# A change to a kernel

A Trainium2 kernel in raw Bass. Each change is traced through the code before it is run; then its result is given, and at the end why.

## The inputs

From the reference program:

~~~python
kernel_name = 'mk_recurrent_d4_jaxref_r8_51d1ce'
~~~

The reference program's inputs, by name, type and shape:

~~~text
L0_attn_x: float32 [16, 256, 128]
L0_attn_mask: bool [256, 256]
L0_attn_Wq: float32 [128, 128]
L0_attn_Wk: float32 [128, 128]
L0_attn_Wv: float32 [128, 128]
L0_attn_Wout: float32 [128, 128]
L0_ffn_Win: float32 [128, 64]
L0_ffn_bin_: float32 [64]
L0_ffn_W1: float32 [64, 16]
L0_ffn_b1: float32 [64, 16]
L0_ffn_W2: float32 [64, 16]
L0_ffn_b2: float32 [64]
L0_ffn_Wout: float32 [64, 128]
L0_ffn_bout: float32 [128]
L1_attn_W_q: float32 [128, 128]
L1_attn_b_q: float32 [128]
L1_attn_W_k: float32 [128, 128]
L1_attn_b_k: float32 [128]
L1_attn_W_v: float32 [128, 128]
L1_attn_b_v: float32 [128]
L1_attn_W_o: float32 [128, 128]
L1_attn_b_o: float32 [128]
L1_ffn_Ws: float32 [8, 128]
L1_ffn_bs: float32 [8]
L1_ffn_W1: float32 [8, 128, 128]
L1_ffn_b1: float32 [8, 128]
L1_ffn_W2: float32 [8, 128, 128]
L1_ffn_b2: float32 [8, 128]
L2_attn_ln_g: float32 [128]
L2_attn_ln_b: float32 [128]
L2_attn_W_in: float32 [128, 512]
L2_attn_conv_w: float32 [256, 1, 4]
L2_attn_conv_b: float32 [256]
L2_attn_W_xp: float32 [256, 40]
L2_attn_W_dt: float32 [8, 256]
L2_attn_dt_bias: float32 [256]
L2_attn_A_log: float32 [256, 16]
L2_attn_D_skip: float32 [256]
L2_attn_W_out: float32 [256, 128]
L2_ffn_Wr: float32 [128, 16]
L2_ffn_br: float32 [16]
L2_ffn_W1: float32 [16, 128, 512]
L2_ffn_b1: float32 [16, 512]
L2_ffn_W2: float32 [16, 512, 128]
L2_ffn_b2: float32 [16, 128]
L3_attn_Wq: float32 [128, 128]
L3_attn_bq: float32 [128]
L3_attn_Wk: float32 [128, 128]
L3_attn_bk: float32 [128]
L3_attn_Wv: float32 [128, 128]
L3_attn_bv: float32 [128]
L3_attn_Wg: float32 [128, 1]
L3_attn_bg: float32 [1]
L3_ffn_wqkv: float32 [2, 128, 1536]
L3_ffn_q_scale: float32 [2, 64]
L3_ffn_k_scale: float32 [2, 64]
L3_ffn_wo: float32 [2, 512, 128]
L3_ffn_ln_g: float32 [2, 128]
L3_ffn_ln_b: float32 [2, 128]
L3_ffn_w1: float32 [2, 128, 682]
L3_ffn_b1: float32 [2, 682]
L3_ffn_w2: float32 [2, 341, 128]
L3_ffn_b2: float32 [2, 128]
~~~

## The kernel

This version passes the check below. Parts that the changes do not touch are left out, as marked.

~~~python
import concourse.bass as bass
from concourse import mybir
from contextlib import ExitStack
from collections import namedtuple
import numpy as np
F32 = mybir.dt.float32
BF16 = mybir.dt.bfloat16
ALU = mybir.AluOpType
ACT = mybir.ActivationFunctionType
AX = mybir.AxisListType
D = 128
SEQ = 256
NB = 2
T = NB * SEQ
TT = T // 128
# ... lines 16 to 20 left out
DEPTH, LH, LD, WIN = 2, 8, 64, 64
# ... lines 22 to 27 left out
PEN_SCALE = 1.0e16
# ... lines 29 to 37 left out
CONSTS = [("ident", 128), ("mean", 128), ("ones", 128), ("before", 128), ("sumsel", 128), ("bd8", 128), ("bd64", 128),
          ("unpad", 4 * 128), ("decrow", SEQ), ("dectok", 2), ("rank8", E1), ("rank16", E2),
          ("dist", 2 * SEQ), ("qcos", SEQ), ("qsin", SEQ), ("kcos", SEQ), ("ksin", SEQ), ("rot", 128),
# ... lines 41 to 55 left out
class Link:
    def __init__(self, eng, sem):
        self.eng, self.sem, self.n = eng, sem, 0
    def __call__(self, ins):
        self.n += 1
        ins.then_inc(self.sem, 1)
        self.eng.wait_ge(self.sem, self.n)
        return ins
# ... lines 64 to 79 left out
LINKS = "act_link dve_link pool_link "
# ... lines 81 to 84 left out
def ln_scalar(nc, act, s, c, PB, link, n=0):
# ... lines 86 to 88 left out
    link(nc.scalar.activation(c.lnr[:], PB[:, 1, :], ACT.Ln, bias=c.eps))
    nc.scalar.activation(c.lnr[:], c.lnr[:], ACT.Exp, scale=-0.5).then_inc(s.ln_rstd, 1)
def ln_vector(nc, dve, s, c, src, dst, PB, link, n=0):
# ... lines 92 to 96 left out
    link(nc.vector.scalar_tensor_tensor(out=c.lnt[:], in0=PB[:, 1, :], scalar=c.eps, in1=c.lnt[:], op0=ALU.add, op1=ALU.mult))
    link(nc.vector.scalar_tensor_tensor(out=c.lnt[:], in0=c.lnt[:], scalar=-3.0, in1=c.lnr[:], op0=ALU.add, op1=ALU.mult))
# ... lines 99 to 101 left out
    link(nc.vector.scalar_tensor_tensor(out=tmp, in0=tmp, scalar=-2.0, in1=recip, op0=ALU.add, op1=ALU.mult))
    return nc.vector.scalar_tensor_tensor(out=dst, in0=num, scalar=-1.0, in1=tmp, op0=ALU.mult, op1=ALU.mult)
def gate_scalar(nc, act, s, c, link):
    link(nc.scalar.activation(c.ga[:], c.Y[:], ACT.Abs))
    link(nc.scalar.activation(c.ga[:], c.ga[:], ACT.Exp, scale=-1.0))
    nc.scalar.activation(c.ga[:], c.ga[:], ACT.Ln, bias=c.one).then_inc(s.gate_log, 1)
# ... lines 108 to 120 left out
UNITS = NH * NB
# ... lines 122 to 134 left out
def turned_on_scalar(m, masked):
    return masked or m % 2 == 1
# ... lines 137 to 139 left out
def att_tensor(nc, pe, s, c, w, b, PB, w_out, fill=None):
# ... lines 141 to 147 left out
        last = nc.tensor.matmul(PB[:, 0, t * 128:(t + 1) * 128], c.XN[:, t * 128:(t + 1) * 128], w.v,
                                start=True, stop=True)
# ... lines 150 to 153 left out
    for i in range(STEPS):
        if i < UNITS and i % 2 == 0:
            if i + 2 > SBANKS:
                pe.wait_ge(s.scores_read, i + 2 - SBANKS)
            for qt in range(2):
                for u in (i, i + 1):
                    g, sq, j = unit(u)
                    q0 = sq * SEQ + qt * 128
                    last = nc.tensor.matmul(PB[:, u % SBANKS, qt * SEQ:(qt + 1) * SEQ], b.QP[32 * j:32 * j + 32, g, q0:q0 + 128],
                                            b.KP[32 * j:32 * j + 32, g, sq * SEQ:(sq + 1) * SEQ], start=True, stop=True)
# ... lines 164 to 175 left out
        if 0 <= m < UNITS and m % 2 == 0:
# ... lines 177 to 180 left out
            for kt in range(2):
                for u in (m, m + 1):
                    g, sq, j = unit(u)
                    last = nc.tensor.matmul(PB[32 * j:32 * j + 32, 7, sq * SEQ:(sq + 1) * SEQ],
                                            b.VT[:, 2 * sq + kt, 4 * g + j, :], b.PT[:, u % BUFS, kt, :],
                                            start=kt == 0, stop=kt == 1, tile_position=(0, 32 * j))
            last.then_inc(s.ctx_ready, 2)
        g = group_at(i, LAG_D)
        if g is not None:
            pe.wait_ge(s.ctx_copied, g + 1)
            if g:
                pe.wait_ge(s.den_taken, g)
            nc.tensor.matmul(PB[:, 6, :], c.sumsel, b.OS[:, g % 2, :], start=True, stop=True).then_inc(s.den_ready, 1)
        if fill and i >= UNITS + LAG_T:
            fill(i - UNITS - LAG_T)
    if fill:
        for k in range(STEPS - UNITS - LAG_T, 9):
            fill(k)
    for g in range(NG):
        pe.wait_ge(s.ctx_scaled, g + 1)
        last = nc.tensor.matmul(PB[:, 0, :], w_out[:, g * 128:(g + 1) * 128], b.Z[:, g, :], start=g == 0, stop=g == NG - 1)
    last.then_inc(s.att_ready, 1)
def copy_queries(nc, act, s, b, PB, bias, masked):
    for g in range(NG):
        act.wait_ge(s.q_ready, g + 1)
        nc.scalar.activation(b.QP[:, g, :], PB[:, g, :], ACT.Identity, scale=float(DH) ** -0.5,
                             bias=bias[:, g:g + 1] if masked else 0.0).then_inc(s.q_copied, 1)
def att_scalar(nc, act, s, c, b, PB, link, masked, fill=None):
    for i in range(STEPS):
        m = i - LAG_P
        if 0 <= m < UNITS and turned_on_scalar(m, masked):
            act.wait_ge(s.probT_ready, m + 1)
            if m >= BUFS:
                act.wait_ge(s.ctx_ready, m - BUFS + 1)
            nc.scalar.activation(b.PT[:, m % BUFS].rearrange("p k q -> p (k q)"), PB[:, SBANKS + m % TBANKS, :],
                                 ACT.Copy).then_inc(turned_done(s, m)[0], 1)
        if i < UNITS:
            act.wait_ge(s.max_taken, i + 1)
            if i >= BUFS:
                act.wait_ge(s.probT_ready, i - BUFS + 1)
            for qt in range(2):
                src = b.TS[:, i % TBUFS, qt, :] if masked else PB[:, i % SBANKS, qt * SEQ:(qt + 1) * SEQ]
                last = nc.scalar.activation(b.PP[:, i % BUFS, qt, :], src, ACT.Exp, scale=-1.0, bias=b.MX[:, i % BUFS, qt:qt + 1])
            last.then_inc(s.exp_done, 1)
        g = group_at(i, LAG_O)
        if g is not None:
            act.wait_ge(s.ctx_ready, GU * (g + 1))
            if g >= 2:
                act.wait_ge(s.ctx_scaled, g - 1)
            nc.scalar.activation(b.OS[:, g % 2, :], PB[:, 7, :], ACT.Copy).then_inc(s.ctx_copied, 1)
        g = group_at(i, LAG_D)
        if g is not None:
            act.wait_ge(s.den_ready, g + 1)
            nc.scalar.activation(b.LG[:], PB[:, 6, :], ACT.Ln).then_inc(s.den_logged, 1)
            act.wait_ge(s.den_logged, g + 1)
            if g >= 2:
                act.wait_ge(s.ctx_scaled, g - 1)
            nc.scalar.activation(b.RG[:, g % 2, :], b.LG[:], ACT.Exp, scale=-1.0).then_inc(s.recip_ready, 1)
            act.wait_ge(s.recip_ready, g + 1)
        if fill and i >= UNITS + LAG_T:
            fill(i - UNITS - LAG_T)
    if fill:
        for k in range(STEPS - UNITS - LAG_T, 9):
            fill(k)
def copy_keys_values(nc, dve, s, w, b, PB, masked):
    for g in range(NG):
        dve.wait_ge(s.k_ready, g + 1)
        if masked:
            nc.vector.tensor_scalar(b.KP[:, g, :], PB[:, 4 + g, :], w.bk[:, g:g + 1], -1.0, ALU.add, ALU.mult).then_inc(s.k_copied, 1)
        else:
            nc.vector.tensor_scalar(b.KP[:, g, :], PB[:, 4 + g, :], -1.0, None, ALU.mult).then_inc(s.k_copied, 1)
    dve.wait_ge(s.zeroed, 1)
    dve.wait_ge(s.v_ready, 1)
    vt = b.VT[:].rearrange("p t h c -> p (t h) c")[:, :, 0:DH]
    vp = PB[:, 0, :].rearrange("p (a c) -> p a c", c=DH)
    if masked:
        for t in range(TT):
            last = nc.vector.tensor_tensor(b.VT[:, t, :, 0:DH], PB[:, 0, t * 128:(t + 1) * 128].rearrange("p (h c) -> p h c", c=DH),
                                           w.bv.rearrange("p (h c) -> p h c", c=DH), ALU.add)
        last.then_inc(s.v_copied, 1)
# ... lines 261 to 268 stand in the diff
            dve.wait_ge(s.probT_ready, m + 1)
            if m >= BUFS:
                dve.wait_ge(s.ctx_ready, m - BUFS + 1)
            nc.vector.tensor_copy(b.PT[:, m % BUFS].rearrange("p k q -> p (k q)"),
                                  PB[:, SBANKS + m % TBANKS, :]).then_inc(turned_done(s, m)[0], 1)
        if i < UNITS:
            g, sq, j = unit(i)
            dve.wait_ge(s.scores_ready, i + 1)
            src = PB[:, i % SBANKS, :].rearrange("p (t k) -> p t k", k=SEQ)
# ... lines 278 to 283 stand in the diff
                src = b.TS[:, i % TBUFS]
            nc.vector.tensor_reduce(b.MX[:, i % BUFS, :], src, AX.X, ALU.min).then_inc(s.max_taken, 1)
        g = group_at(i, LAG_D + 1)
        if g is not None:
            dve.wait_ge(s.recip_ready, g + 1)
# ... lines 289 to 297 stand in the diff
        link(nc.gpsimd.tensor_tensor(b.DT[:], b.DT[:], b.RG[:, g % 2, :], ALU.mult))
        nc.gpsimd.tensor_tensor(b.Z[:, g, :], b.OS[:, g % 2, :], b.DT[:], ALU.mult).then_inc(s.ctx_scaled, 1)
L0_SEMS = LN_SEMS + ATT_SEMS + GATE_SEMS + LINKS + "hid_ready hid_done ffn_ready y_ready "
def layer0(nc, c, w, PB):
    with ExitStack() as ctx:
        s = semaphores(nc, ctx, L0_SEMS)
        s = s._replace(scores_read=s.exp_done)
        b = att_buffers(nc, ctx, "l0", H=[2, T])
        with nc.Block() as block:
            @block.tensor
            def _(pe):
                ln_tensor(nc, pe, s, c, c.X[:], PB)
                def hidden_layer(i):
                    if i > 8:
                        return
                    if i < 8:
                        if i >= 2:
                            pe.wait_ge(s.hid_done, i - 1)
                        else:
                            pe.wait_ge(s.exp_done, UNITS)
                        nc.tensor.matmul(PB[:, 2 + i % 2, :], w.w1[:, i * 128:(i + 1) * 128], c.XN[:],
                                         start=True, stop=True).then_inc(s.hid_ready, 1)
                    if i:
                        pe.wait_ge(s.hid_done, i)
                        nc.tensor.matmul(PB[:, 1, :], w.w2[:, (i - 1) * 128:i * 128], b.H[:, (i - 1) % 2, :],
                                         start=i == 1, stop=i == 8).then_inc(s.ffn_ready, 1)
                att_tensor(nc, pe, s, c, w, b, PB, w.out, hidden_layer)
            @block.scalar
            def _(act):
                link = Link(act, s.act_link)
                act.preload_act_table_set(EXP_LN)
                ln_scalar(nc, act, s, c, PB, link)
                def hidden_layer(i):
                    if i < 8:
                        act.wait_ge(s.hid_ready, i + 1)
                        if i >= 2:
                            act.wait_ge(s.ffn_ready, i - 1)
                        nc.scalar.activation(b.H[:, i % 2, :], PB[:, 2 + i % 2, :], ACT.Relu, bias=w.b1c[:, i:i + 1]).then_inc(s.hid_done, 1)
                copy_queries(nc, act, s, b, PB, None, False)
                att_scalar(nc, act, s, c, b, PB, link, False, hidden_layer)
                act.wait_ge(s.y_ready, 1)
                gate_scalar(nc, act, s, c, link)
            @block.vector
            def _(dve):
                link = Link(dve, s.dve_link)
                ln_vector(nc, dve, s, c, c.X[:], c.XN[:], PB, link).then_inc(s.xn_ready, 1)
                copy_keys_values(nc, dve, s, w, b, PB, False)
                att_vector(nc, dve, s, c, b, PB, link, False)
                dve.wait_ge(s.att_ready, 1)
                dve.wait_ge(s.xn_ready, 1)
                link(nc.vector.tensor_tensor(c.S[:], PB[:, 0, :], c.XN[:], ALU.add))
                dve.wait_ge(s.ffn_ready, 8)
                nc.vector.tensor_scalar(c.Y[:], PB[:, 1, :], w.bout, None, ALU.add).then_inc(s.y_ready, 1)
                dve.wait_ge(s.y_ready, 1)
# ... lines 352 to 358 stand in the diff
           "logits_ready logits_shifted route_exp pmax_ready route_ready pmaxT_ready routeT_ready xp_ready "
           "routeT_copied keep_ready hid_ready hid_done ffn_ready y_ready count_ready count_taken yT_ready saved ")
def layer1(nc, c, w, r, it, x_mid, s_mid, PB):
    with ExitStack() as ctx:
        s = semaphores(nc, ctx, L1_SEMS)
        b = buffers(nc, ctx, "l1", QF=[T], KV=[TT, 257], KM=[NB, 128], KS=[NB, 128], RG=[T], LG=[T], CT=[T], DN=[T],
                    LO=[TT, E1], EX=[TT, E1], OH=[TT, E1], WK=[TT, E1], M1=[TT], SM=[TT], PX=[TT, 128],
                    XP=[T], OT=[T], PEN=[T, BF16], H=[2, T])
        with nc.Block() as block:
            @block.tensor
            def _(pe):
                ln_tensor(nc, pe, s, c, c.X[:], PB)
                pe.wait_ge(s.xn_ready, 1)
                for t in range(TT):
                    last = nc.tensor.matmul(PB[:, 0, t * E1:(t + 1) * E1], c.XN[:, t * 128:(t + 1) * 128], w.s,
                                            start=True, stop=True)
                last.then_inc(s.logits_ready, 1)
                for t in range(TT):
                    last = nc.tensor.matmul(PB[:, 2 + t // 2, t % 2 * 256:t % 2 * 256 + 256],
                                            c.XN[:, t * 128:(t + 1) * 128], w.kv, start=True, stop=True)
                last.then_inc(s.kv_ready, 1)
                nc.tensor.matmul(PB[:, 1, :], w.q, c.XN[:], start=True, stop=True).then_inc(s.q_ready, 1)
                pe.wait_ge(s.kf_ready, 1)
                for sq in range(NB):
                    for t in range(2):
                        last = nc.tensor.matmul(PB[:, 4 + sq, 0:129], b.KV[:, 2 * sq + t, 0:128], b.KV[:, 2 * sq + t, 128:257],
                                                start=t == 0, stop=t == 1)
                last.then_inc(s.kvsum_ready, 1)
                pe.wait_ge(s.pmax_ready, 1)
                pe.wait_ge(s.route_ready, 1)
                for t in range(TT):
                    last = nc.tensor.transpose(PB[:, 0, t * 128:(t + 1) * 128], b.PX[:, t, :], c.ident)
                last.then_inc(s.pmaxT_ready, 1)
                for t in range(TT):
                    last = nc.tensor.transpose(PB[0:E1, 2, t * 128:(t + 1) * 128], b.OH[:, t, :], c.ident)
                last.then_inc(s.routeT_ready, 1)
                pe.wait_ge(s.qf_relu, 1)
                for t in range(TT):
                    o = PB[:, 1, t * E1:(t + 1) * E1]
                    nc.tensor.matmul(o, c.before, b.OH[:, t, :], start=True, stop=t == 0)
                    for u in range(t):
                        nc.tensor.matmul(o, c.ones, b.OH[:, u, :], start=False, stop=u == t - 1)
                for t in range(TT):
                    last = nc.tensor.matmul(PB[:, 1, TT * E1:TT * E1 + E1], c.ones, b.OH[:, t, :], start=t == 0, stop=t == TT - 1)
                last.then_inc(s.count_ready, 1)
                pe.wait_ge(s.kvsum_masked, 1)
                pe.wait_ge(s.qf_ready, 1)
                for sq in range(NB):
                    last = nc.tensor.matmul(PB[:, 6, sq * SEQ:(sq + 1) * SEQ], b.KM[:, sq, :], b.QF[:, sq * SEQ:(sq + 1) * SEQ],
                                            start=True, stop=True)
                last.then_inc(s.num_ready, 1)
                for sq in range(NB):
                    last = nc.tensor.matmul(PB[:, 7, sq * SEQ:(sq + 1) * SEQ], b.KS[:, sq, :], b.QF[:, sq * SEQ:(sq + 1) * SEQ],
                                            start=True, stop=True)
                last.then_inc(s.den_ready, 1)
                pe.wait_ge(s.xp_ready, 1)
                pe.wait_ge(s.keep_ready, 1)
                for e in range(E1 + 1):
                    if e < E1:
                        if e >= 2:
                            pe.wait_ge(s.hid_done, e - 1)
                        nc.tensor.matmul(PB[:, 4 + e % 2, :], w.w1[:, e * 128:(e + 1) * 128], b.XP[:], start=True, stop=False)
                        nc.tensor.matmul(PB[:, 4 + e % 2, :], c.identb[0:E1, e:e + 1].broadcast_to([E1, 128]), b.PEN[0:E1, :],
                                         start=False, stop=True).then_inc(s.hid_ready, 1)
                    if e:
                        pe.wait_ge(s.hid_done, e)
                        nc.tensor.matmul(PB[:, 3, :], w.w2[:, (e - 1) * 128:e * 128], b.H[:, (e - 1) % 2, :],
                                         start=e == 1, stop=False).then_inc(s.ffn_ready, 1)
                nc.tensor.matmul(PB[:, 3, :], w.b2[0:E1, :], b.OT[0:E1, :], start=False, stop=True).then_inc(s.ffn_ready, 1)
                pe.wait_ge(s.ctx_scaled, 1)
                pe.wait_ge(s.count_taken, 1)
                nc.tensor.matmul(PB[:, 1, :], w.o, b.CT[:], start=True, stop=True).then_inc(s.att_ready, 1)
                pe.wait_ge(s.y_ready, 1)
                for t in range(TT):
                    last = nc.tensor.transpose(PB[:, 0, t * 128:(t + 1) * 128], c.Y[:, t * 128:(t + 1) * 128], c.ident)
                last.then_inc(s.yT_ready, 1)
            @block.scalar
            def _(act):
                link = Link(act, s.act_link)
# ... lines 438 to 446 left out
                link(nc.scalar.activation(b.LG[:], PB[:, 7, :], ACT.Ln, bias=c.aeps))
                nc.scalar.activation(b.RG[:], b.LG[:], ACT.Exp, scale=-1.0).then_inc(s.recip_ready, 1)
# ... lines 449 to 454 left out
            def _(dve):
                link = Link(dve, s.dve_link)
# ... lines 457 to 482 left out
                for sq in range(NB):
                    nc.vector.tensor_tensor(b.KM[:, sq, :], PB[:, 4 + sq, 0:128], c.bd8, ALU.mult)
                    last = nc.vector.tensor_scalar(b.KS[:, sq, :], c.bd8, PB[:, 4 + sq, 128:129], None, ALU.mult)
# ... lines 486 to 514 left out
            def _(pool):
                nc.gpsimd.memset(b.KV[:, :, 256:257].rearrange("p t o -> p (t o)"), 1.0).then_inc(s.ones_set, 1)
                pool.wait_ge(s.qf_relu, 1)
                nc.gpsimd.tensor_tensor(b.QF[:].rearrange("p (s n) -> p s n", n=SEQ), b.QF[:].rearrange("p (s n) -> p s n", n=SEQ),
                                        c.decrow.unsqueeze(1).broadcast_to([128, NB, SEQ]), ALU.mult).then_inc(s.qf_ready, 1)
        clear(nc, s)
def place_tokens(nc, r, tiles, y_mid):
    with ExitStack() as ctx:
        s = semaphores(nc, ctx, "dve_link places_ready scattered")
        off = ctx.enter_context(nc.sbuf_tensor("off", [128, E1], F32))
        pos = ctx.enter_context(nc.sbuf_tensor("pos", [128, tiles], F32))
        idx = ctx.enter_context(nc.sbuf_tensor("idx", [128, tiles], mybir.dt.int32))
        with nc.Block() as block:
            @block.vector
            def _(dve):
                link = Link(dve, s.dve_link)
# ... lines 531 to 533 left out
                link(nc.vector.tensor_tensor(r.route[:], r.route[:], off[:].unsqueeze(1).broadcast_to([128, tiles, E1]), ALU.mult))
# ... lines 535 to 537 left out
            def _(pool):
                pool.wait_ge(s.places_ready, 1)
                for t in range(tiles):
                    pool.indirect_dma_start(out=y_mid, out_offset=bass.IndirectOffsetOnAxis(ap=idx[:, t:t + 1], axis=0),
                                            in_=r.y[:, t, :], in_offset=None).then_inc(s.scattered, 16)
                pool.wait_ge(s.scattered, 16 * tiles)
# ... lines 544 to 551 left out
def layer2(nc, c, w, wf, PB):
    with ExitStack() as ctx:
        s = semaphores(nc, ctx, L2_SEMS)
        b = buffers(nc, ctx, "l2", XM=[T], XI=[2, NB, TAPS - 1 + SEQ], XC=[2, T], ZS=[2, T], DL=[2, T], DU=[2, T],
# ... lines 556 to 559 left out
        def hid_wait(eng, k):
            if k % 2:
                eng.wait_ge(s.hid_odd, (k + 1) // 2)
            else:
                eng.wait_ge(s.hid_even, k // 2 + 1)
        with nc.Block() as block:
# ... lines 566 to 634 left out
            def _(act):
                link = Link(act, s.act_link)
# ... lines 637 to 653 left out
                nc.scalar.activation(b.EE[:], b.EE[:], ACT.Exp, scale=-1.0).then_inc(s.dt_exp, 1)
                act.preload_act_table_set(LN)
                act.wait_ge(s.dt_u, 1)
                nc.scalar.activation(b.DU[:], b.UU[:], ACT.Ln).then_inc(s.dt_log, 1)
# ... lines 658 to 670 left out
                for n in range(NS):
                    if n >= 2:
                        act.wait_ge(s.state_ready, n - 1)
                    for k in range(2):
                        last = nc.scalar.activation(b.DA[:, n % 2, k, :].rearrange("p (s t) -> p s t", t=SEQ)[:, :, 1:SEQ],
                                                    b.DL[:, k, :].rearrange("p (s t) -> p s t", t=SEQ)[:, :, 1:SEQ],
                                                    ACT.Exp, scale=c.aneg[:, k * NS + n:k * NS + n + 1])
# ... lines 678 to 690 left out
            def _(dve):
                link = Link(dve, s.dve_link)
# ... lines 693 to 743 left out
                nc.vector.tensor_scalar(b.UU[:], b.EE[:], 1.0, None, ALU.add).then_inc(s.dt_u, 1)
                dve.wait_ge(s.dt_u, 1)
                link(nc.vector.scalar_tensor_tensor(out=b.EE[:], in0=b.UU[:], scalar=-1.0, in1=b.EE[:], op0=ALU.add, op1=ALU.subtract))
                dve.wait_ge(s.dt_log, 1)
                link(nc.vector.tensor_tensor(b.EE[:], b.DU[:], b.EE[:], ALU.subtract))
                nc.vector.scalar_tensor_tensor(out=b.DL[:], in0=b.DL[:], scalar=0.0, in1=b.EE[:], op0=ALU.max,
                                               op1=ALU.add).then_inc(s.delta_ready, 1)
                dve.wait_ge(s.delta_ready, 1)
                dve.wait_ge(s.silu_x, 2)
                link(nc.vector.tensor_tensor(b.DU[:], b.DL[:], b.XC[:], ALU.mult))
                def hidden(k):
                    dve.wait_ge(s.hid_ready, k + 1)
                    if k >= 4:
                        dve.wait_ge(s.ffn_ready, k - 3)
                    nc.vector.tensor_scalar(b.H[:, k % 4, :], PB[:, HID_BANKS[k % 3], :], w.b1[:, k:k + 1], 0.0,
                                            ALU.add, ALU.max).then_inc(s.hid_odd, 1)
                def weigh(e):
                    dve.wait_ge(s.bank_done, e + 1)
                    dve.wait_ge(s.gateT_ready, e + 1)
                    nc.vector.tensor_tensor(b.YB[:, e % 2, :], b.YB[:, e % 2, :], PB[:, 6, :], ALU.mult).then_inc(s.weighted, 1)
                for n in range(NS):
                    dve.wait_ge(s.b_ready, n + 1)
                    nc.vector.tensor_tensor(b.DB[:, n % 2, :, :], b.DU[:], PB[:, 0, :].unsqueeze(1).broadcast_to([128, 2, T]),
                                            ALU.mult).then_inc(s.drive_ready, 1)
                    hidden(HTILES * n + 1)
                    dve.wait_ge(s.drive_ready, n + 1)
                    dve.wait_ge(s.decay_ready, n + 1)
                    if n >= 2:
                        dve.wait_ge(s.part_ready, n - 1)
                    nc.vector.tensor_tensor_scan(b.ST[:, n % 2].rearrange("p k t -> p (k t)"), b.DA[:, n % 2].rearrange("p k t -> p (k t)"),
                                                 b.DB[:, n % 2].rearrange("p k t -> p (k t)"), 0.0, ALU.mult, ALU.add).then_inc(s.state_ready, 1)
                    dve.wait_ge(s.state_ready, n + 1)
                    hidden(HTILES * n + 3)
                    if n:
                        weigh(n - 1)
                dve.wait_ge(s.y_summed, 1)
                for k in range(2):
                    last = nc.vector.scalar_tensor_tensor(out=b.YA[:, k, :], in0=b.XC[:, k, :], scalar=w.dskip[:, k:k + 1],
                                                          in1=b.YA[:, k, :], op0=ALU.mult, op1=ALU.add)
                link(last)
                nc.vector.tensor_tensor(b.EE[:], b.YA[:], b.ZS[:], ALU.mult).then_inc(s.y_gated, 1)
                weigh(E2 - 1)
                dve.wait_ge(s.mamba_ready, 1)
                link(nc.vector.tensor_tensor(c.S[:], PB[:, 0, :], c.XN[:], ALU.add))
                dve.wait_ge(s.acc_done, E2)
                gate_vector(nc, dve, s, c, link)
            @block.gpsimd
            def _(pool):
                link = Link(pool, s.pool_link)
                for k in range(2):
                    nc.gpsimd.memset(b.XI[:, k, :, 0:TAPS - 1], 0.0)
                last = nc.gpsimd.memset(b.DA[:].rearrange("p a k (s t) -> p (a k s) t", t=SEQ)[:, :, 0:1], 0.0)
                last.then_inc(s.pads_set, 1)
                def add_bank(e):
                    pool.wait_ge(s.weighted, e + 1)
                    if e == 0:
                        nc.gpsimd.tensor_copy(c.Y[:], b.YB[:, 0, :]).then_inc(s.acc_done, 1)
                    else:
                        nc.gpsimd.tensor_tensor(c.Y[:], c.Y[:], b.YB[:, e % 2, :], ALU.add).then_inc(s.acc_done, 1)
                    pool.wait_ge(s.acc_done, e + 1)
                pool.wait_ge(s.gates_ready, 1)
                for n in range(NS):
                    if n >= 2:
                        pool.wait_ge(s.gateT_ready, n - 1)
                    nc.gpsimd.tensor_copy(b.GS[:, n % 2], b.OA[:, :, n:n + 1].broadcast_to([128, TT, 128])).then_inc(s.gate_spread, 1)
                    pool.wait_ge(s.state_ready, n + 1)
                    pool.wait_ge(s.c_copied, n + 1)
                    cn = b.CN[:, n % 2, :].unsqueeze(1).broadcast_to([128, 2, T])
                    out = b.CH if n else b.YA
                    nc.gpsimd.tensor_tensor(out[:], b.ST[:, n % 2], cn, ALU.mult).then_inc(s.part_ready, 1)
                    pool.wait_ge(s.part_ready, n + 1)
                    if n:
                        last = nc.gpsimd.tensor_tensor(b.YA[:], b.YA[:], b.CH[:], ALU.add)
                        if n < NS - 1:
                            link(last)
                        else:
                            last.then_inc(s.y_summed, 1)
                        add_bank(n - 1)
# ... lines 822 to 834 stand in the diff
                ln_tensor(nc, pe, s, c, c.X[:], PB)
                pe.wait_ge(s.xn_ready, 1)
                nc.tensor.matmul(PB[:, 2, :], w.grow, c.XN[:], start=True, stop=True)
                for t in range(TT):
                    last = nc.tensor.matmul(PB[:, 3, t:t + 1], c.XN[:, t * 128:(t + 1) * 128], w.gcol, start=True, stop=True)
                last.then_inc(s.gate_ready, 1)
                pe.wait_ge(s.gate_raw, 1)
                att_tensor(nc, pe, s, c, w, b, PB, c.unpad)
            @block.scalar
            def _(act):
                link = Link(act, s.act_link)
                act.preload_act_table_set(EXP_LN)
                ln_scalar(nc, act, s, c, PB, link)
                act.wait_ge(s.gate_raw, 1)
                link(nc.scalar.activation(b.GU[:], b.GA[:], ACT.Abs))
                link(nc.scalar.activation(b.GU[:], b.GU[:], ACT.Exp, scale=-1.0))
                act.preload_act_table_set(LN)
                nc.scalar.activation(b.GU[:], b.GU[:], ACT.Ln, bias=c.one).then_inc(s.gate_exp, 1)
                act.preload_act_table_set(EXP_LN)
                act.wait_ge(s.gate_u, 1)
                link(nc.scalar.activation(b.GJ[:], b.GU[:, 0:T], ACT.Exp))
                nc.scalar.activation(b.GI[:], b.GU[:, T:T + TT], ACT.Exp).then_inc(s.gi_ready, 1)
                act.wait_ge(s.gi_ready, 1)
                link(nc.scalar.activation(b.PI[:], b.GI[:], ACT.Exp, scale=-float(np.log(SEQ - 2)), bias=c.pow))
# ... lines 859 to 866 stand in the diff
            def _(dve):
                link = Link(dve, s.dve_link)
                ln_vector(nc, dve, s, c, c.X[:], c.XN[:], PB, link).then_inc(s.xn_ready, 1)
                dve.wait_ge(s.gate_ready, 1)
                nc.vector.tensor_scalar(b.GA[:, 0:T], PB[:, 2, :], w.bg, None, ALU.add)
                nc.vector.tensor_scalar(b.GA[:, T:T + TT], PB[:, 3, 0:TT], w.bg, None, ALU.add).then_inc(s.gate_raw, 1)
                dve.wait_ge(s.gate_raw, 1)
                dve.wait_ge(s.gate_exp, 1)
                nc.vector.scalar_tensor_tensor(out=b.GU[:], in0=b.GA[:], scalar=0.0, in1=b.GU[:], op0=ALU.min,
                                               op1=ALU.subtract).then_inc(s.gate_u, 1)
                copy_keys_values(nc, dve, s, w, b, PB, True)
# ... lines 878 to 908 stand in the diff
            "probT_copied ctx_ready ctx_recip ctx_scaled o_ready x_added hn_ready gate_in_ready gelu_done val_ready hid_ready "
            "out_ready layer_done ")
NW = SEQ // WIN
NT = LI // 128
FT = [(0, 128), (128, 128), (256, HIDL - 256)]
def layer3_ffn(nc, c, ws, PB):
    with ExitStack() as ctx:
        s = semaphores(nc, ctx, L3F_SEMS)
        b = buffers(nc, ctx, "l3f", HS=[NB, SEQ], HN=[T], RW=[2, T], SQ=[2, T], C1=[2, T], C2=[2, T], NR=[2, T], RN=[2, T],
                    QK=[2 * NT, T], VL=[NB, 3, LI], MX=[NW], SH=[2, T], PP=[2, T], PT=[2, T], OF=[NT, T], LG=[T], DT=[T],
                    RG=[2, T], G=[3, T], HH=[3, T])
        F = c.XN
        U, A = 2 * NT, NT * NB
        with nc.Block() as block:
            @block.tensor
            def _(pe):
                for l in range(DEPTH):
                    w, u0, a0 = ws[l], l * U, l * A
                    pe.wait_ge(s.shift_done, 2 * l + 1)
                    hs = b.HS[:].rearrange("p s t -> p (s t)")
                    for u in range(U + 1):
                        if u < U:
                            if u >= 2:
                                pe.wait_ge(s.raw_copied, u0 + u - 1)
                            nc.tensor.matmul(PB[:, u % 2, :], w.qkv[:, u * 128:(u + 1) * 128], hs, start=True, stop=True).then_inc(s.raw_ready, 1)
                        if u < NB * 3:
                            sq, o = divmod(u, 3)
                            if u >= 2:
                                pe.wait_ge(s.v_copied, NB * 3 * l + u - 1)
                            t0 = sq * SEQ + o * WIN
                            nc.tensor.matmul(PB[:, 6 + u % 2, :], hs[:, t0:t0 + 128], w.qkv[:, 2 * LI:3 * LI], start=True, stop=True).then_inc(s.v_ready, 1)
                        if u:
                            v = u - 1
                            if v >= 2:
                                pe.wait_ge(s.norm_taken, u0 + v - 1)
                                pe.wait_ge(s.sin_done, u0 + v - 1)
                            pe.wait_ge(s.raw_copied, u0 + v + 1)
                            nc.tensor.matmul(PB[:, 4 + v % 2, :], c.rotq[l] if v < NT else c.rotk[l], b.RW[:, v % 2, :],
                                             start=True, stop=True).then_inc(s.rot_ready, 1)
                            pe.wait_ge(s.squared, u0 + v + 1)
                            nc.tensor.matmul(PB[:, 2 + v % 2, :], c.bd64, b.SQ[:, v % 2, :], start=True, stop=True).then_inc(s.norm_ready, 1)
                    pe.wait_ge(s.v_copied, NB * 3 * (l + 1))
                    pe.wait_ge(s.norm_taken, u0 + U)
                    pe.wait_ge(s.sin_done, u0 + U)
                    pe.wait_ge(s.qk_ready, u0 + U)
                    for m in range(A + 3):
                        if m < A:
                            hp, sq = divmod(m, NB)
                            if m >= 2:
                                pe.wait_ge(s.win_shifted, a0 + m - 1)
                            for win in range(NW):
                                q0 = sq * SEQ + win * WIN
                                k0 = q0 - WIN if win else q0
                                for h in range(2):
                                    r = slice(LD * h, LD * h + LD)
                                    last = nc.tensor.matmul(PB[r, m % 2, win * 128:win * 128 + 2 * WIN], b.QK[r, hp, q0:q0 + WIN],
                                                            b.QK[r, NT + hp, k0:k0 + 2 * WIN], start=win == 0, stop=False,
                                                            skip_group_check=True)
                            last = nc.tensor.matmul(PB[:, m % 2, :], c.identb, c.windowb, start=False, stop=True, skip_group_check=True)
                            last.then_inc(s.win_ready, 1)
                        v = m - 2
                        if 0 <= v < A:
                            pe.wait_ge(s.prob_ready, a0 + v + 1)
                            if v >= 2:
                                pe.wait_ge(s.probT_copied, a0 + v - 1)
                            for win in range(NW):
                                last = nc.tensor.transpose(PB[:, 2 + v % 2, win * 128:(win + 1) * 128],
                                                           b.PP[:, v % 2, win * 128:(win + 1) * 128], c.ident)
                            last.then_inc(s.probT_ready, 1)
                        v = m - 3
                        if 0 <= v < A:
                            hp, sq = divmod(v, NB)
                            if sq == 0 and hp >= 2:
                                pe.wait_ge(s.ctx_scaled, l * NT + hp - 1)
                            pe.wait_ge(s.probT_copied, a0 + v + 1)
                            k = 4 + 2 * (hp % 2)
                            for win in range(NW):
                                o0 = sq * SEQ + win * WIN
                                for h in range(2):
                                    r = slice(LD * h, LD * h + LD)
                                    p = b.PT[:, v % 2, win * 128 + h * WIN:win * 128 + h * WIN + WIN]
                                    f0 = (2 * hp + h) * LD
                                    nc.tensor.matmul(PB[r, k, o0:o0 + WIN], b.VL[:, sq, max(win - 1, 0), f0:f0 + LD], p,
# ... lines 992 to 1002 left out
                    for i, (f0, fn) in enumerate(FT):
                        nc.tensor.matmul(PB[0:fn, 2 + i, :], w.wg[:, f0:f0 + fn], b.HN[:], start=True, stop=True).then_inc(s.gate_in_ready, 1)
                        nc.tensor.matmul(PB[0:fn, 5 + i, :], w.wa[:, f0:f0 + fn], b.HN[:], start=True, stop=True).then_inc(s.val_ready, 1)
                    for i, (f0, fn) in enumerate(FT):
# ... lines 1007 to 1010 left out
            def _(act):
                link = Link(act, s.act_link)
                act.preload_act_table_set(EXP_LN)
                for l in range(DEPTH):
                    w, u0, a0 = ws[l], l * U, l * A
                    for u in range(U + 1):
# ... lines 1017 to 1023 left out
                        if u < NB * 3:
                            sq, o = divmod(u, 3)
                            act.wait_ge(s.v_ready, NB * 3 * l + u + 1)
                            nc.scalar.activation(b.VL[:, sq, o, :], PB[:, 6 + u % 2, :], ACT.Copy).then_inc(s.v_copied, 1)
                        if u:
                            v = u - 1
                            act.wait_ge(s.norm_guarded, u0 + v + 1)
                            link(nc.scalar.activation(b.NR[:, v % 2, :], b.NR[:, v % 2, :], ACT.Ln, scale=NORM_SCALE))
                            if v >= 2:
                                act.wait_ge(s.qk_ready, u0 + v - 1)
                            nc.scalar.activation(b.RN[:, v % 2, :], b.NR[:, v % 2, :], ACT.Exp, scale=-0.5, bias=c.lnnorm).then_inc(s.rnorm_ready, 1)
                    for m in range(A + 4):
                        if m < A:
# ... lines 1037 to 1039 left out
                            nc.scalar.activation(b.PP[:, m % 2, :], b.SH[:, m % 2, :], ACT.Exp, scale=8.0).then_inc(s.prob_ready, 1)
# ... lines 1041 to 1047 left out
                        if 0 <= v and v % NB == NB - 1:
                            hp = v // NB
                            act.wait_ge(s.ctx_ready, a0 + v + 1)
                            link(nc.scalar.activation(b.LG[:], PB[:, 5 + 2 * (hp % 2), :], ACT.Ln))
                            if l or hp >= 2:
                                act.wait_ge(s.ctx_scaled, l * NT + hp - 1)
                            nc.scalar.activation(b.RG[:, hp % 2, :], b.LG[:], ACT.Exp, scale=-1.0).then_inc(s.ctx_recip, 1)
                            act.wait_ge(s.ctx_recip, l * NT + hp + 1)
                    ln_scalar(nc, act, s, c, PB, link, l)
                    for i, (f0, fn) in enumerate(FT):
# ... lines 1058 to 1063 left out
            def _(dve):
                link = Link(dve, s.dve_link)
# ... lines 1066 to 1070 left out
                two = lambda x: x.unsqueeze(1).broadcast_to([128, NB, SEQ])
                for l in range(DEPTH):
# ... lines 1073 to 1075 left out
                    for u in range(U + 1):
                        seq = lambda x: x.rearrange("p (s t) -> p s t", t=SEQ)
                        if u < U:
# ... lines 1079 to 1093 left out
                            dve.sem_inc(s.norm_guarded, 1)
# ... lines 1095 to 1100 left out
                    for m in range(A + 5):
# ... lines 1102 to 1111 left out
                        if 0 <= v and v % NB == NB - 1:
                            hp = v // NB
# ... lines 1114 to 1123 left out
                    for i, (f0, fn) in enumerate(FT):
# ... lines 1125 to 1148 left out
def network(nc, x, consts, w0, w1, w2, w2f, w3, w3f, out, layers):
    tokens = x.shape[0]
    chunks = tokens // T
    with ExitStack() as ctx:
# ... lines 1153 to 1155 left out
        tiles = {n: sb(n, parts) for n, parts, _ in pieces}
        c = view(tiles["consts"], CONSTS)
        v0, v1, v2, v3 = view(tiles["w0s"], W0), view(tiles["w1s"], W1), view(tiles["w2s"], W2), view(tiles["w3s"], W3)
        per_layer = columns(W3F)[1] // DEPTH
        ws = [view(tiles["w3fs"][:, l * per_layer:(l + 1) * per_layer], W3F_LAYER) for l in range(DEPTH)]
# ... lines 1161 to 1168 left out
        with ExitStack() as pro:
            s = semaphores(nc, pro, "loaded exped folded fold_ready dve_link")
            with nc.Block() as block:
                @block.sync
                def _(sp):
                    for n, _, src in pieces:
                        sp.dma_start(tiles[n][:], src).then_inc(s.loaded, 16)
# ... lines 1176 to 1184 left out
                def _(dve):
                    link = Link(dve, s.dve_link)
# ... lines 1187 to 1238 left out
        with nc.Fori(0, chunks) as it:
            with ExitStack() as io:
                s = semaphores(nc, io, GATE_SEMS + "x_loaded s_loaded y_loaded yT_ready y_ready act_link dve_link ")
                with nc.Block() as block:
# ... lines 1243 to 1254 left out
                    def _(act):
                        act.preload_act_table_set(EXP_LN)
                        act.wait_ge(s.y_ready, 1)
                        gate_scalar(nc, act, s, c, Link(act, s.act_link))
                    @block.vector
                    def _(dve):
# ... lines 1261 to 1265 left out
                        gate_vector(nc, dve, s, c, Link(dve, s.dve_link))
# ... lines 1267 to 1290 left out
def constants():
# ... lines 1292 to 1312 left out
    k["dist"] = (2.0 - np.abs(q - np.arange(SEQ)[None, None, :])).reshape(128, 2 * SEQ)
# ... lines 1314 to 1319 left out
    scale = base[None, :] ** ((t - SEQ // 2) / f(WIN // 2))[:, None]
    rep = lambda a: np.tile(a.T, (4, 1))
    cos, sin = np.cos(fr), np.sin(fr)
    k["qcos"], k["qsin"], k["kcos"], k["ksin"] = rep(cos * scale), rep(sin * scale), rep(cos / scale), rep(sin / scale)
# ... lines 1324 to 1337 left out
    k["lnpen"] = one * -np.log(PEN_SCALE)
# ... lines 1339 to 1400 left out
~~~

## The check

Each version is built for the chip and then run in the instruction-level simulator with its race detector on. The run must end, and the outputs must be finite and agree with the reference within bounds. A version can fail by a data race, a semaphore race, a deadlock, NaN or inf, wrong values, a read of memory that it has not written, or a refusal by the build. The simulator fills memory that was never written with NaN and refuses most reads of bytes that still belong to an earlier tile. The race detector takes semaphore waits and drains, with what follows from them, as order. Queue order serves between TensorE's matmuls and transposes, except in the row-tile case below; on another engine it does not order a compute instruction's write after an earlier compute instruction's read, whatever the distance. It also counts as data races, when nothing orders them, two engines on one PSUM bank and 32-partition quadrant, reads included; two matmuls from different row tiles of one tiling mode into one bank and quadrant; and two Pool instructions in which different Q7 cores both read or both write the same 16 partitions, the cores being counted from each operand's start partition. A wait on an engine's compute instruction covers its earlier compute instructions. Most reads of SBUF or PSUM bytes last written under another tensor's name are refused, padding included.

## Change 1, to the kernel above

~~~diff
--- before.py
+++ after.py
@@ -261,8 +261,6 @@
     else:
         nc.vector.tensor_copy(vt, vp).then_inc(s.v_copied, 1)
 def att_vector(nc, dve, s, c, b, PB, link, masked):
-    if masked:
-        dve.wait_ge(s.logpen_ready, 1)
     for i in range(STEPS + 1):
         m = i - LAG_P
         if 0 <= m < UNITS and not turned_on_scalar(m, masked):
@@ -278,6 +276,8 @@
             if masked:
                 if i >= TBUFS:
                     dve.wait_ge(s.exp_done, i - TBUFS + 1)
+                if i in (0, 4):
+                    dve.wait_ge(s.logpen_ready, sq + 1)
                 nc.vector.scalar_tensor_tensor(out=b.TS[:, i % TBUFS], in0=src, scalar=LN_PEN_SCALE, in1=b.LP[:, 2 * sq:2 * sq + 2, :],
                                                op0=ALU.add, op1=ALU.subtract).then_inc(s.scores_masked, 1)
                 dve.wait_ge(s.scores_masked, i + 1)
@@ -289,9 +289,10 @@
             if g:
                 dve.wait_ge(s.ctx_scaled, g)
             nc.vector.tensor_tensor(b.DT[:], PB[:, 6, :], b.RG[:, g % 2, :], ALU.mult).then_inc(s.den_taken, 1)
-def att_gpsimd(nc, pool, s, b, link):
+def pad_values(nc, s, b, link):
     link(nc.gpsimd.memset(b.VT[:], 0.0))
     nc.gpsimd.memset(b.VT[:, :, :, DH:DH + 1].rearrange("p t h c -> p (t h) c"), 1.0).then_inc(s.zeroed, 1)
+def att_gpsimd(nc, pool, s, b, link):
     for g in range(NG):
         pool.wait_ge(s.den_taken, g + 1)
         link(nc.gpsimd.tensor_scalar(b.DT[:], b.DT[:], -1.0, 2.0, ALU.mult, ALU.add))
@@ -352,7 +353,9 @@
                 gate_vector(nc, dve, s, c, link)
             @block.gpsimd
             def _(pool):
-                att_gpsimd(nc, pool, s, b, Link(pool, s.pool_link))
+                link = Link(pool, s.pool_link)
+                pad_values(nc, s, b, link)
+                att_gpsimd(nc, pool, s, b, link)
         clear(nc, s)
 L1_SEMS = (LN_SEMS + LINKS + "q_ready qf_relu qf_ready kv_ready kv_biased kf_ready kvsum_ready "
            "kvsum_masked num_ready den_ready recip_ready ctx_scaled att_ready att_done ones_set "
@@ -822,13 +825,33 @@
                 add_bank(E2 - 1)
         clear(nc, s)
 L3_SEMS = (LN_SEMS + ATT_SEMS + LINKS + "logpen_ready gate_ready gate_raw gate_exp gate_u "
-           "gi_ready penq_ready ")
+           "gi_ready pen_ready ")
 def layer3_attention(nc, c, w, PB):
     with ExitStack() as ctx:
         s = semaphores(nc, ctx, L3_SEMS)
         s = s._replace(scores_read=s.scores_masked)
         b = att_buffers(nc, ctx, "l3", TS=[TBUFS, 2, SEQ], LP=[TT, SEQ], PQ=[TT, SEQ], T1=[TT, SEQ], T2=[TT, SEQ], GA=[T + TT],
                         GU=[T + TT], GJ=[T], NJ=[T], GI=[TT], AI=[TT], PI=[TT])
+        def penalties(sq, link):
+            tiles = (2 * sq, 2 * sq + 1)
+            gates = slice(sq * SEQ, (sq + 1) * SEQ)
+            ai = lambda t: b.AI[:, t:t + 1]
+            for t in tiles:
+                nc.vector.tensor_scalar(b.T2[:, t, :], b.GJ[:, gates], ai(t), 1.0, ALU.add, ALU.min)
+                last = nc.vector.tensor_scalar(b.T1[:, t, :], b.NJ[:, gates], ai(t), 0.0, ALU.add, ALU.max)
+            link(last)
+            for t in tiles:
+                nc.vector.tensor_scalar(b.T1[:, t, :], b.T1[:, t, :], ai(t), None, ALU.mult)
+                last = nc.vector.tensor_scalar(b.T2[:, t, :], b.T2[:, t, :], b.GI[:, t:t + 1], None, ALU.mult)
+            link(last)
+            both = slice(2 * sq, 2 * sq + 2)
+            link(nc.vector.tensor_tensor(b.T1[:, both], b.T1[:, both], b.T2[:, both], ALU.add))
+            for t in tiles:
+                last = nc.vector.tensor_scalar(b.T2[:, t, :], c.dist[:, t % 2 * SEQ:(t % 2 + 1) * SEQ], b.PI[:, t:t + 1], 1.0, ALU.add, ALU.min)
+            link(last)
+            link(nc.vector.tensor_scalar(b.T2[:, both], b.T2[:, both], 1e-32, None, ALU.max))
+            link(nc.vector.tensor_tensor(b.T1[:, both], b.T1[:, both], b.T2[:, both], ALU.mult))
+            return nc.vector.tensor_scalar(b.PQ[:, both], b.T1[:, both], 1e-32, None, ALU.max)
         with nc.Block() as block:
             @block.tensor
             def _(pe):
@@ -859,8 +882,9 @@
                 act.sem_inc(s.gi_ready, 1)
                 act.preload_act_table_set(LN)
                 copy_queries(nc, act, s, b, PB, c.bqs, True)
-                act.wait_ge(s.penq_ready, 1)
-                nc.scalar.activation(b.LP[:], b.PQ[:], ACT.Ln, scale=PEN_SCALE).then_inc(s.logpen_ready, 1)
+                for sq in range(NB):
+                    act.wait_ge(s.pen_ready, sq + 1)
+                    nc.scalar.activation(b.LP[:, 2 * sq:2 * sq + 2], b.PQ[:, 2 * sq:2 * sq + 2], ACT.Ln, scale=PEN_SCALE).then_inc(s.logpen_ready, 1)
                 act.preload_act_table_set(EXP_LN)
                 att_scalar(nc, act, s, c, b, PB, link, True)
             @block.vector
@@ -878,31 +902,16 @@
                 dve.wait_ge(s.gi_ready, 2)
                 link(nc.vector.tensor_scalar(b.NJ[:], b.GJ[:], -1.0, None, ALU.mult))
                 link(nc.vector.tensor_scalar(b.AI[:], b.GI[:], -1.0, 1.0, ALU.mult, ALU.add))
-                gates = lambda x, t: x[:, t // 2 * SEQ:(t // 2 + 1) * SEQ]
-                ai = lambda t: b.AI[:, t:t + 1]
-                for t in range(TT):
-                    nc.vector.tensor_scalar(b.T2[:, t, :], gates(b.GJ, t), ai(t), 1.0, ALU.add, ALU.min)
-                    last = nc.vector.tensor_scalar(b.T1[:, t, :], gates(b.NJ, t), ai(t), 0.0, ALU.add, ALU.max)
-                link(last)
-                for t in range(TT):
-                    last = nc.vector.tensor_scalar(b.T1[:, t, :], b.T1[:, t, :], ai(t), None, ALU.mult)
-                link(last)
-                for t in range(TT):
-                    last = nc.vector.scalar_tensor_tensor(out=b.T1[:, t, :], in0=b.T2[:, t, :], scalar=b.GI[:, t:t + 1], in1=b.T1[:, t, :],
-                                                          op0=ALU.mult, op1=ALU.add)
-                link(last)
-                for t in range(TT):
-                    last = nc.vector.tensor_scalar(b.T2[:, t, :], c.dist[:, t % 2 * SEQ:(t % 2 + 1) * SEQ], b.PI[:, t:t + 1], 1.0,
-                                                   ALU.add, ALU.min)
-                link(last)
-                link(nc.vector.scalar_tensor_tensor(out=b.T1[:], in0=b.T2[:], scalar=1e-32, in1=b.T1[:], op0=ALU.max, op1=ALU.mult))
-                nc.vector.tensor_scalar(b.PQ[:], b.T1[:], 1e-32, None, ALU.max).then_inc(s.penq_ready, 1)
+                for sq in range(NB):
+                    penalties(sq, link).then_inc(s.pen_ready, 1)
                 att_vector(nc, dve, s, c, b, PB, link, True)
                 dve.wait_ge(s.att_ready, 1)
                 link(nc.vector.tensor_copy(c.S[:], PB[:, 0, :]))
             @block.gpsimd
             def _(pool):
-                att_gpsimd(nc, pool, s, b, Link(pool, s.pool_link))
+                link = Link(pool, s.pool_link)
+                pad_values(nc, s, b, link)
+                att_gpsimd(nc, pool, s, b, link)
         clear(nc, s)
 L3F_SEMS = (LN_SEMS + GATE_SEMS + LINKS + "pad_set shift_done raw_ready raw_copied squared norm_ready norm_taken norm_guarded rot_ready "
             "cos_done sin_done rnorm_ready rot_summed qk_ready v_ready v_copied win_ready win_shifted prob_ready probT_ready "
~~~

### Trace

1. The hunks, in order.
 - `att_vector` start: the `logpen_ready >= 1` wait goes.
 - `att_vector` loop: a wait on `logpen_ready` for `sq + 1` appears at i = 0 and i = 4, ahead of the `b.TS` write.
 - `att_gpsimd`: its two memsets of `b.VT` move to `pad_values`, with `zeroed`.
 - layer0 pool block: calls both functions with one `Link`.
 - `L3_SEMS`: `penq_ready` becomes `pen_ready`.
 - layer3: new `penalties(sq, link)` over T1, T2, PQ, tiles 2*sq and 2*sq+1.
 - layer3 scalar: one Ln over [4, 256] becomes two over [2, 256], each with its own wait and increment.
 - layer3 vector: the four-tile chain becomes two calls of `penalties`.
 - layer3 pool: as in layer0.

2. Pool split. Does any order change? Both callers make one `Link(pool, s.pool_link)`, run the linked memset of VT, then the memset of the ones column with `.then_inc(s.zeroed, 1)`, then the `den_taken` loop. Passing one link object keeps its count in step with the semaphore. The emitted stream is the old one. The printed callers are layer0 and layer3, and both were changed.

3. Semaphore names. `s.penq_ready` had one increment on VectorE and one wait on ScalarE, and both lines are removed. The shared attention functions cannot name it, since layer0 has no such field. `logpen_ready` stays in `L3_SEMS`. In layer0 the new wait sits under `if masked`, so the missing field is never looked up. The semaphore count is unchanged.

4. `penalties(0)`, by hand. Tiles 0 and 1, gates 0:256.
 - T2[0], T1[0], T2[1], T1[1] are written from GJ, NJ, AI. NJ and AI were each linked just before. `link(last)` waits on the T1[1] write, which covers the three earlier ones.
 - T1[t] *= AI and T2[t] *= GI, in place, four instructions on separate tiles; `link(last)` again.
 - T1 += T2 over `both` = 0:2, linked. This link also finishes the read of T2 before T2 is rewritten from `c.dist` and PI.
 - `link(last)`, then max with 1e-32 in place, linked; T1 *= T2, linked; PQ[0:2] = max(T1, 1e-32), which returns and increments `pen_ready` to 1.

 The Trainium skill's VectorE page warns that the drain does not make a same-engine read after write safe without a semaphore. Every dependent pair here has a link between, so no gap remains.

5. `penalties(1)` starts right after the unlinked PQ write. Does its first write hit bytes still being read? It writes T2[2], T1[2], T2[3], T1[3]; the pending instruction reads T1[0:2] and writes PQ[0:2]. They are disjoint. Its last instruction writes PQ[2:4] while ScalarE may be reading PQ[0:2]: disjoint again. `pen_ready` reaches 2.

6. Are the gate inputs ready? `dve.wait_ge(s.gi_ready, 2)` stands before NJ and AI. On ScalarE, GJ is linked, GI carries the first increment, PI is linked, and `act.sem_inc(s.gi_ready, 1)` follows that wait. So GJ, GI and PI are all complete at 2.

7. Are values the same? Old: T2*GI + T1*AI, then max(T2', 1e-32) times that, then max 1e-32. New: the same terms, with separate instructions in place of fused ones. Old gates were `t // 2 * SEQ`, which is `sq * SEQ` for tiles 2*sq and 2*sq+1. The dist slice uses `t % 2` in both: columns 0:256 and 256:512. Storing fp32 between the steps costs at most a rounding.

8. Operands. Each `tensor_scalar` takes [128, 256] or [128, 2, 256] fp32 SBUF data, a [128, 1] pointer scalar or an immediate, and `None` for an absent second operation, a form already printed. The two `tensor_tensor` inputs start at partition 0. Slice objects as indices are already used (`PB[r, ...]`). Nothing here asks for a new instruction kind.

9. ScalarE. sq = 0: wait `pen_ready >= 1`, Ln of PQ[0:2] into LP[0:2], `logpen_ready` = 1. sq = 1: wait 2, Ln into LP[2:4], `logpen_ready` = 2. The LN table is preloaded before and EXP_LN after both, so each Ln finds a set holding it. Could it deadlock? VectorE issues both `penalties` calls before `att_vector`, and neither waits on attention. `copy_queries` comes first on ScalarE but needs only `q_ready`; VectorE's K and V copies precede the penalties as before. No cycle forms.

10. The riskiest place: does `i in (0, 4)` match the first read of each half of LP? `unit` is in left-out lines. Printed uses constrain it: j runs over 32-partition quadrants, so 0..3; bank 7 holds both sequences of a group and is copied once per group; so a group is 4 heads by 2 sequences, 8 units. The pairs (m, m+1) interleave kt, so their j must differ, or the second `start` would clear the first's bits in that bank and quadrant. The natural order is sq = (i % 8) // 4, j = i % 4. Then i = 0 waits for 1 and reads LP[0:2]; i = 1..3 read the same half; i = 4 waits for 2 and reads LP[2:4]; i = 8 returns to LP[0:2], already covered; the last unit reads LP[2:4], also covered.

11. What if the second half were read before i = 4? From i = TBUFS the line `dve.wait_ge(s.exp_done, i - TBUFS + 1)` stands before the read, and the Exp that increments it comes after both Ln on ScalarE; a wait on it covers them. So only units below TBUFS would depend on the mapping at all.

12. The removed wait also stood before the whole loop. At i = 0, `turned_on_scalar` is true for every masked m, so VectorE does no PT copy; before the stt it only waits `scores_ready`. The new wait at i = 0 then covers ScalarE's work through the first Ln, `copy_queries` included. The second Ln touches PQ[2:4] and LP[2:4], which no VectorE instruction writes after `pen_ready` = 2, and no PSUM.

13. `logpen_ready` and `pen_ready` each have one incrementing engine, rising 1 then 2, and the waits are in order. Both are waited to their final 2 inside the block, before `clear`. That leaves nothing for a semaphore race.

14. Weighing. No fault was found. The riskiest access is the read of LP[2:4] at i = 4, closed by `dve.wait_ge(s.logpen_ready, sq + 1)` with the unit order that the bank 7 use implies, and backed by the `exp_done` wait. The forecast is that the version passes.

Verdict before the run: it passes the check (chance of passing: 92 in 100).

### Result

The version passed the check.

## Why change 1 passed

A near version deadlocked:

~~~text
DeadlockException: Deadlock detected!
simulate(): machine quiescent with 63 timeline(s) still parked — deadlock:
  core 0 I-3015: parked on SemWait { wait: SyncWait { sync_type: semaphore, id: 141, ant_name: Some("v_copied"), wait_mode: sem_ge_imm, wait_value: Some(1), wait_reg: None }, receive_overhead_ns: 29 }
  core 0 I-3436: parked on SemWait { wait: SyncWait { sync_type: semaphore, id: 113, ant_name: Some("pen_first"), wait_mode: sem_ge_imm, wait_value: Some(1), wait_reg: None }, receive_overhead_ns: 8 }
[cut]
~~~

From that version to this one (the hunks that bear on the fault; 4 others are left out):

~~~diff
--- before.py
+++ after.py
@@ -290,7 +290,8 @@
                 dve.wait_ge(s.ctx_scaled, g)
             nc.vector.tensor_tensor(b.DT[:], PB[:, 6, :], b.RG[:, g % 2, :], ALU.mult).then_inc(s.den_taken, 1)
-def att_gpsimd(nc, pool, s, b, link):
+def pad_values(nc, s, b, link):
     link(nc.gpsimd.memset(b.VT[:], 0.0))
     nc.gpsimd.memset(b.VT[:, :, :, DH:DH + 1].rearrange("p t h c -> p (t h) c"), 1.0).then_inc(s.zeroed, 1)
+def att_gpsimd(nc, pool, s, b, link):
     for g in range(NG):
         pool.wait_ge(s.den_taken, g + 1)
@@ -900,6 +903,6 @@
                 link(nc.vector.tensor_scalar(b.NJ[:], b.GJ[:], -1.0, None, ALU.mult))
                 link(nc.vector.tensor_scalar(b.AI[:], b.GI[:], -1.0, 1.0, ALU.mult, ALU.add))
-                dve.sem_inc(s.gates_derived, 1)
-                penalties(nc.vector, 0, link).then_inc(s.pen_first, 1)
+                for sq in range(NB):
+                    penalties(sq, link).then_inc(s.pen_ready, 1)
                 att_vector(nc, dve, s, c, b, PB, link, True)
                 dve.wait_ge(s.att_ready, 1)
@@ -908,6 +911,5 @@
             def _(pool):
                 link = Link(pool, s.pool_link)
-                pool.wait_ge(s.gates_derived, 1)
-                penalties(nc.gpsimd, 1, link).then_inc(s.pen_second, 1)
+                pad_values(nc, s, b, link)
                 att_gpsimd(nc, pool, s, b, link)
         clear(nc, s)
~~~

The easiest place to break is the `zeroed` handshake. In layer3, VectorE runs `copy_keys_values(nc, dve, s, w, b, PB, True)`, which holds `dve.wait_ge(s.zeroed, 1)`, before it derives NJ and AI and computes any penalty. GpSimd alone raises `zeroed`. In this version `pad_values(nc, s, b, link)` is the first call in the pool block, with no foreign wait in front, so `zeroed` always arrives.

The near version put `pool.wait_ge(s.gates_derived, 1)` and `penalties(nc.gpsimd, 1, link)` ahead of `att_gpsimd`, which still held the memsets. `dve.sem_inc(s.gates_derived, 1)` stood after `copy_keys_values`. VectorE waited for `zeroed`, GpSimd for `gates_derived`: a cycle certain on every schedule. The rule is the code's own: each queue issues in order, so an increment behind a blocked wait never comes.

The message shows what follows: I-3015 parked on `v_copied`, which VectorE raises only after the `zeroed` wait, and I-3436 parked on `pen_first`, raised later still. The pair itself, on `zeroed` and `gates_derived`, is likely in the cut part. The split of `LP` holds through `dve.wait_ge(s.logpen_ready, sq + 1)`. A chip was not run.

The trace in hindsight. The forecast was right. Step 2 decided the handshake: the pool stream is the old one, memsets before the `den_taken` loop. Step 9 supports it with the order on VectorE and ScalarE, though it does not trace the `zeroed` wait inside `copy_keys_values`. Step 14 ranked the `LP` read as riskiest; the near run shows the pool order as the other place that can break. The reason in step 3 that the shared attention functions cannot name `penq_ready` since layer0 lacks it is false: `att_vector` names `logpen_ready` under `if masked`, a field that the same step calls missing in layer0. Its conclusion that no use of the old name remains stands by the pass. Step 14 overstates step 10: the use of bank 7 does not by itself imply the unit order, since other orders also keep the j of each pair distinct. Step 10 rested on the left-out `unit` ("natural order"); step 11 narrows that doubt to units below `TBUFS`, whose value is left out too. The pass settles for the simulator that the waits at i = 0 and i = 4 suffice, and that the unfused values stay within the check's bounds.

To carry over. When work is moved to or split across another engine's queue, list what that queue must still signal afterwards, and check that no wait placed ahead of that signal depends on an increment that the engine waiting for the signal issues only behind that wait.
